# A change to a kernel

A Trainium2 kernel in raw Bass. Each change is traced through the code before it is run; then its result is given, and at the end why.

## The inputs

From the reference program:

~~~python
kernel_name = 'mk_decoder_postln_d2_seqx_r4_7a1782'
~~~

The reference program's inputs, by name, type and shape:

~~~text
x: float32 [32, 100, 256]
ctx_1024: float32 [32, 361, 256]
L0_attn_Wq: float32 [256, 512]
L0_attn_bq: float32 [512]
L0_attn_Wk: float32 [256, 512]
L0_attn_bk: float32 [512]
L0_attn_Wv: float32 [256, 512]
L0_attn_bv: float32 [512]
L0_attn_Wo: float32 [512, 256]
L0_attn_bo: float32 [256]
L0_xattn_Wq_c: float32 [256, 256]
L0_xattn_bq_c: float32 [256]
L0_xattn_Wk_s: float32 [256, 256]
L0_xattn_bk_s: float32 [256]
L0_xattn_Wv_s: float32 [256, 256]
L0_xattn_bv_s: float32 [256]
L0_xattn_Wq_s: float32 [256, 256]
L0_xattn_bq_s: float32 [256]
L0_xattn_Wk_c: float32 [256, 256]
L0_xattn_bk_c: float32 [256]
L0_xattn_Wv_c: float32 [256, 256]
L0_xattn_bv_c: float32 [256]
L0_xattn_Wg: float32 [256, 512]
L0_xattn_bg: float32 [256]
L0_ffn_gate_w: float32 [256, 64]
L0_ffn_gate_b: float32 [64]
L0_ffn_w1: float32 [64, 256, 1024]
L0_ffn_b1: float32 [64, 1024]
L0_ffn_w2: float32 [64, 1024, 256]
L0_ffn_b2: float32 [64, 256]
L1_attn_W_kqv: float32 [256, 768]
L1_attn_m: float32 [16, 1, 1]
L1_xattn_Wq: float32 [256, 256]
L1_xattn_bq: float32 [256]
L1_xattn_Wk: float32 [256, 256]
L1_xattn_bk: float32 [256]
L1_xattn_Wv: float32 [256, 256]
L1_xattn_bv: float32 [256]
L1_xattn_Wo: float32 [256, 256]
L1_xattn_bo: float32 [256]
L1_xattn_rel_k_table: float32 [65, 16]
L1_xattn_rel_v_table: float32 [65, 16]
L1_ffn_w_gate: float32 [768, 256]
L1_ffn_w_up: float32 [768, 256]
L1_ffn_w_down: float32 [256, 768]
~~~

## The kernel

This version passes the check below. Parts that the changes do not touch are left out, as marked.

~~~python
from contextlib import ExitStack
import concourse.bass as bass
from concourse import mybir
F32 = mybir.dt.float32
U32 = mybir.dt.uint32
ALU = mybir.AluOpType
ACT = mybir.ActivationFunctionType
AX = mybir.AxisListType
P = 128
LN_EPS = 1e-5
ROUND = 12582912.0
TINY = 1e-12
# ... lines 13 to 20 left out
    def sb(self, name, shape, dt=F32):
        return self.ctx.enter_context(self.nc.sbuf_tensor(f"{self.stage}_{name}", shape, dt))
    def ps(self, name, shape, dt=F32):
        return self.ctx.enter_context(self.nc.psum_tensor(f"{self.stage}_{name}", shape, dt))
    def sem(self, name):
        self.sems.append(self.nc.alloc_semaphore(name=f"{self.stage}_{name}"))
        return self.sems[-1]
class Chain:
    def __init__(self, eng, sem, per):
        self.eng, self.sem, self.per, self.n, self.turn = eng, sem, per, 0, 0
    def start(self, turn):
        self.turn, self.n = turn, 0
# ... lines 33 to 38 left out
def at(x, i):
    v = x[:, bass.ds(i, 1)]
    return v.rearrange("p a b -> p (a b)") if len(v.shape) == 3 else v.rearrange("p a b c -> p (a b) c")
class Turn:
    def __init__(self, i, parity, half):
        self.i, self.parity, self.half = i, parity, half
# ... lines 45 to 47 left out
    def within(self, n):
        return not isinstance(self.i, int) or 0 <= self.i < n
def turns(eng, body, first, loop_from, loop_to, last):
    for i in range(first, loop_from):
        body(Turn(i, i % 2, i // 2))
    with eng.Fori(0, (loop_to - loop_from) // 2) as j:
        for k in range(2):
            i = loop_from + k
            body(Turn(2 * j + i, i % 2, j + i // 2))
    for i in range(loop_to, last):
        body(Turn(i, i % 2, i // 2))
class Round:
# ... lines 60 to 64 left out
    def half(self, n):
        return self.round * (self.period // n) + self.phase // n
    def within(self, n):
        return not isinstance(self.i, int) or 0 <= self.i < n
# ... lines 69 to 79 left out
    S, B, _ = stats.shape
# ... lines 81 to 109 left out
def linear_attention(nc, io, keep):
    B, S, D = io["x"].shape
    E = io["L0_attn_Wq"].shape[1]
    KC, EC = D // P, E // P
    G = 4
    TURNS = B // G
    N = G * S
    y_nat = keep["y"]
    with ExitStack() as ctx:
# ... lines 119 to 130 left out
        xT = m.sb("xT", [P, 2, KC, N])
# ... lines 132 to 137 left out
        den = m.sb("den", [S, G])
# ... lines 139 to 339 left out
def mutual_attention(nc, io, keep):
    B, S, D = io["x"].shape
    L = io["ctx_1024"].shape[1]
    KC = D // P
# ... lines 344 to 346 left out
    SCALE = float(D) ** -0.5
    y_nat, mean, rstd = keep["y"], keep["mean"], keep["rstd"]
    with ExitStack() as ctx:
# ... lines 350 to 366 left out
        ctx_T = m.sb("ctx_T", [P, 2, KC, L])
        xn = m.sb("xn", [S, 2, D])
        xT = m.sb("xT", [P, KC, S])
# ... lines 370 to 417 left out
        s_ctx = [m.sem(f"context{v}_loaded") for v in range(2)]
        s_xn = m.sem("rows_normalised")
# ... lines 420 to 536 left out
        def _(dve):
# ... lines 538 to 553 left out
            def turn(t):
                prev, b, nxt = t + -1, t, t + 1
                if nxt.within(B):
                    for n, out in enumerate((xn[:, nxt.parity, :], at(y_nat, nxt.i))):
                        last = nc.vector.tensor_scalar(out, at(y_nat, nxt.i), mean[:, bass.ds(nxt.i, 1)],
                                                       rstd[:, bass.ds(nxt.i, 1)], ALU.subtract, ALU.mult)
                        last.then_inc((s_xn, s_xn_kept)[n], 1)
# ... lines 561 to 565 left out
                if nxt.within(B):
# ... lines 567 to 574 left out
                    nc.vector.tensor_scalar(nmx1[:], mx1[:], -SCALE, None, ALU.mult).then_inc(s_mx1, 1)
# ... lines 576 to 578 left out
                    nc.vector.tensor_scalar(nmx2[:], mx2[:], -SCALE, None, ALU.mult).then_inc(s_mx2, 1)
# ... lines 580 to 596 left out
                if prev.within(B):
                    dve.wait_ge(s_out, prev.i + 2)
                    dve.wait_ge(s_xn_kept, prev.i + 1)
                    nc.vector.tensor_tensor(at(y_nat, prev.i), ps_out, at(y_nat, prev.i), ALU.add).then_inc(s_sum, 1)
                    dve.wait_ge(s_sum, prev.i + 1)
                    nc.vector.bn_stats(at(keep["stats"], prev.i), at(y_nat, prev.i)).then_inc(s_stats, 1)
            turns(dve, turn, -1, 1, B - 1, B + 1)
        @block.tensor
        def _(pe):
            def mm(out, lhsT, rhs, k, n, start=None, stop=None):
                return nc.tensor.matmul(out, lhsT, rhs, start=(k == 0) if start is None else start,
                                        stop=(k == n - 1) if stop is None else stop)
# ... lines 609 to 626 left out
            pe.sem_inc(s_y, 2)
            pe.sem_inc(s_s2, 2)
            pe.sem_inc(s_p1T, 1)
            pe.sem_inc(s_t, 1)
            pe.sem_inc(s_out, 1)
            def turn(t):
                prev, b, nxt = t + -1, t, t + 1
                v, vn = b.parity, nxt.parity
                if nxt.within(B):
                    pe.wait_ge(s_xn, nxt.i + 1)
# ... lines 637 to 670 left out
                if nxt.within(B):
# ... lines 672 to 675 left out
                    pe.wait_ge(s_ctx[vn], 32 * nxt.half + 32)
# ... lines 677 to 679 left out
                    mm(ps_s1[0:S, 0:L], rows[:], sel_c[:], 1, 2).then_inc(s_s1, 1)
# ... lines 681 to 706 left out
def routed_ffn(nc, io, keep):
    B, S, D = io["x"].shape
    E, _, H = io["L0_ffn_w1"].shape
    KC, HC = D // P, H // P
    TOP, CAP = 3, P
    G = 4
    GROUPS = B // G
    FAR = 1 << 17
    y_nat, mean, rstd = keep["y"], keep["mean"], keep["rstd"]
    x_rows = nc.dram_tensor("moe_x_rows", (B * S + CAP, D), F32, kind="Internal").ap()
    y_rows = [nc.dram_tensor(f"moe_y_rows{v}", (B * S + CAP, D), F32, kind="Internal").ap() for v in range(2)]
    DEEP = 4
    table = nc.dram_tensor("moe_table", (CAP * E, 2), U32, kind="Internal").ap()
    with ExitStack() as ctx:
        m = Names(nc, ctx, "moe")
        ident = m.sb("ident", [P, P])
        before = m.sb("before", [S, S])
# ... lines 724 to 759 left out
        w2 = m.sb("w2", [P, DEEP, HC, D])
# ... lines 761 to 772 left out
        sem = m.sem
# ... lines 774 to 793 left out
        s_stats, s_took = sem("stats_ready"), sem("waits_taken")
        block = ctx.enter_context(nc.Block())
        @block.sync
        def _(sp):
# ... lines 798 to 805 left out
            sp.dma_start(y_rows[1][0:B * S].rearrange("(r p) d -> p r d", p=P),
                         zeros[:].unsqueeze(1).to_broadcast([P, B * S // P, D])).then_inc(s_spare, 16)
# ... lines 808 to 818 left out
            for e in range(DEEP):
                sp.dma_start(w1[:, e], io["L0_ffn_w1"][e].rearrange("(c p) h -> p c h", p=P)).then_inc(s_w1[e], 16)
                sp.dma_start(w2[:, e], io["L0_ffn_w2"][e].rearrange("(c p) d -> p c d", p=P)).then_inc(s_w2[e], 16)
                sp.dma_start(b2[:, e], io["L0_ffn_b2"][e].partition_broadcast(P)).then_inc(s_b2[e], 16)
            def keep_rows(g):
                sp.wait_ge(s_xg, g.i + 1)
                sp.sem_inc(s_took, 1)
# ... lines 826 to 841 left out
        def _(pool):
# ... lines 843 to 859 left out
            def route(g):
                v = g.parity
                pool.wait_ge(s_slots, g.i + 1)
                pool.sem_inc(s_took, 1)
# ... lines 864 to 874 left out
            def gather(t):
                v = t.parity
                pool.wait_ge(s_xeT, t.i + 1)
                pool.sem_inc(s_took, 1)
                nc.gpsimd.tensor_copy(place[:, v:v + 1], at(places, t.i)[:, 0:1]).then_inc(s_col, 1)
                pool.wait_ge(s_col, t.i + 1)
                pool.sem_inc(s_took, 1)
# ... lines 882 to 884 left out
            def add(t):
                v = t.parity
                if not isinstance(t.i, int) or t.i > 1:
                    pool.wait_ge(s_added[v], 16 * t.half)
                    pool.sem_inc(s_took, 1)
                nc.gpsimd.tensor_copy(place_out[:, v:v + 1], at(places, t.i)[:, 0:1]).then_inc(s_col_out, 1)
                pool.wait_ge(s_ye_sb, t.i + 3)
                pool.sem_inc(s_took, 1)
                pool.wait_ge(s_col_out, t.i + 1)
                pool.sem_inc(s_took, 1)
# ... lines 895 to 928 left out
        def _(pe):
            def mm(out, lhsT, rhs, k, n):
                return nc.tensor.matmul(out, lhsT, rhs, start=(k == 0), stop=(k == n - 1))
            pe.wait_ge(s_w, 16 * 3)
            pe.wait_ge(s_const, 10)
            pe.sem_inc(s_h, 4)
            pe.sem_inc(s_ye, 2)
            pe.sem_inc(s_xeT, 2)
# ... lines 937 to 965 left out
            def rowsT(e):
                v = e.phase % 2
                pe.wait_ge(s_xe[v], 16 * e.half(2) + 16)
# ... lines 969 to 998 left out
        def _(dve):
# ... lines 1000 to 1002 left out
            dve.sem_inc(s_ye_sb, 2)
            dve.sem_inc(s_yb, 2)
            dve.sem_inc(s_hot_pos, 1)
            dve.sem_inc(s_earlier, 1)
            def route(t):
                g, nxt, far = t, t + 1, t + 2
                if far.within(GROUPS):
                    if not isinstance(far.i, int) or far.i > 1:
                        dve.wait_ge(s_xg_out[far.parity], 32 * far.half)
# ... lines 1012 to 1016 left out
                if nxt.within(GROUPS):
# ... lines 1018 to 1022 left out
                    dve.sem_inc(s_took, 1)
# ... lines 1024 to 1027 left out
                    dve.sem_inc(s_took, 1)
# ... lines 1029 to 1045 left out
                if g.within(GROUPS):
# ... lines 1047 to 1056 left out
                    nc.vector.tensor_tensor(logit[:], top_v[:, v, :, 0:TOP],
                                            top_v[:, v, :, 0:1].to_broadcast([S, G, TOP]), ALU.subtract).then_inc(s_logit, 1)
# ... lines 1059 to 1065 left out
                    if not isinstance(g.i, int) or g.i > 1:
                        dve.wait_ge(s_scat[v], g.half * (16 * G * TOP))
                    nc.vector.tensor_copy(slot_u[:, v], slot[:])
                    nc.vector.tensor_copy(entry[:, v, :, :, 0], row_f[:].unsqueeze(2).to_broadcast([S, G, TOP]))
                    nc.vector.tensor_tensor(entry[:, v, :, :, 1].bitcast(F32), expd[:],
                                            recs[:].unsqueeze(2).to_broadcast([S, G, TOP]), ALU.mult).then_inc(s_slots, 1)
# ... lines 1072 to 1080 left out
            def expert(t):
# ... lines 1082 to 1089 left out
                if not isinstance(t.i, int) or t.i > 1:
                    dve.wait_ge(s_added[v], 16 * t.half(2))
# ... lines 1092 to 1096 left out
            for g in range(GROUPS):
# ... lines 1098 to 1101 left out
                for b in range(g * G, (g + 1) * G):
                    nc.vector.bn_stats(keep["stats"][:, b, :], y_nat[:, b, :]).then_inc(s_stats, 1)
# ... lines 1104 to 1114 left out
def causal_heads(nc, io, keep):
    B, S, D = io["x"].shape
    NH = io["L1_attn_m"].shape[0]
    HD = D // NH
    KC = D // P
    HC = NH // KC
# ... lines 1121 to 1123 left out
    HALF = NH // 2
    RING = 4
    SCALE = float(D) ** -0.5
    LOW = -1e30
    y_nat, mean, rstd = keep["y"], keep["mean"], keep["rstd"]
    with ExitStack() as ctx:
# ... lines 1130 to 1136 left out
        parity = m.sb("parity", [P, 2])
        ident = m.sb("ident", [P, P])
        xn = m.sb("xn", [S, RING, D])
        xT = m.sb("xT", [P, KC, S])
        qT = m.sb("qT", [P, KC, S])
# ... lines 1142 to 1163 left out
        sem = m.sem
        s_w, s_const, s_head, s_ones = sem("weights"), sem("constants"), sem("head_masks"), sem("values_preset")
        s_rel, s_bias, s_par = sem("distances"), sem("bias_table"), sem("parity_masks")
        s_xn, s_xT, s_xT_sb = sem("rows_normalised"), sem("xT_transposed"), sem("xT_stored")
        s_k, s_q, s_q_sb, s_k_sb = sem("k_projected"), sem("q_projected"), sem("q_stored"), sem("k_spread")
        s_v, s_v_sb = sem("values"), sem("values_stored")
        s_s, s_sc, s_mx = sem("scores"), sem("scores_biased"), sem("maxima")
# ... lines 1171 to 1183 left out
        def _(pool):
# ... lines 1185 to 1201 left out
            def turn(t):
                for h in range(2):
                    half = slice(h * HALF, (h + 1) * HALF)
# ... lines 1205 to 1210 left out
        def _(act):
            act.sem_inc(s_p, 2)
# ... lines 1213 to 1218 left out
            def weights(b, h):
                half = slice(h * HALF, (h + 1) * HALF)
                act.wait_ge(s_low, 2 * b.i + (h + 1))
                act.wait_ge(s_t, 2 * b.i + (h + 1))
                nc.scalar.activation(prob[:, half], low[:, half], ACT.Exp).then_inc(s_p, 1)
            def turn(t):
# ... lines 1225 to 1231 left out
                if far.within(B):
                    act.wait_ge(s_xT, far.i + 1)
                    nc.scalar.copy(xT[:], ps_xT).then_inc(s_xT_sb, 1)
# ... lines 1235 to 1243 left out
                if far.within(B):
                    act.wait_ge(s_q, far.i + 1)
                    nc.scalar.copy(qT[:], ps_q).then_inc(s_q_sb, 1)
# ... lines 1247 to 1253 left out
        def _(dve):
            dve.wait_ge(s_head, 3)
            nc.vector.reduce_sum(parity[:], in_head[:].rearrange("p (j e) -> p e j", e=2), AX.X).then_inc(s_par, 1)
            dve.sem_inc(s_att, 1)
            def biased(b, h):
                half = slice(h * HALF, (h + 1) * HALF)
                dve.wait_ge(s_s, b.i + 1)
# ... lines 1261 to 1267 left out
                nc.vector.reduce_max(mx[:, half], sc[:, half], AX.X).then_inc(s_mx, 1)
            def turn(t):
# ... lines 1270 to 1282 left out
                if prev.within(B):
                    dve.wait_ge(s_att, prev.i + 2)
                    nc.vector.tensor_tensor(at(y_nat, prev.i), att[:].rearrange("p h d -> p (h d)"),
                                            xn[:, prev.phase, :], ALU.add).then_inc(s_sum, 1)
                if far.within(B):
                    if not isinstance(far.i, int) or far.i >= RING:
                        dve.wait_ge(s_sum, far.i - (RING - 1))
                    nc.vector.tensor_scalar(xn[:, far.phase, :], at(y_nat, far.i), mean[:, bass.ds(far.i, 1)],
                                            rstd[:, bass.ds(far.i, 1)], ALU.subtract, ALU.mult).then_inc(s_xn, 1)
                if prev.within(B):
                    dve.wait_ge(s_sum, prev.i + 1)
                    nc.vector.bn_stats(at(keep["stats"], prev.i), at(y_nat, prev.i)).then_inc(s_stats, 1)
# ... lines 1295 to 1299 left out
        def _(pe):
            def mm(out, lhsT, rhs, k, n):
                return nc.tensor.matmul(out, lhsT, rhs, start=(k == 0), stop=(k == n - 1))
            pe.wait_ge(s_w, 32)
            pe.wait_ge(s_const, 3)
            pe.sem_inc(s_t, 2)
            def scores(b):
# ... lines 1307 to 1317 left out
                last.then_inc(s_s, 1)
# ... lines 1319 to 1350 left out
            def turn(t):
                prev, b, nxt, far = t + -1, t, t + 1, t + 2
                if nxt.within(B):
                    scores(nxt)
                    for k in range(KC):
                        last = mm(ps_v, xT[:, k, :], w[:, k, 2 * D:3 * D], k, KC)
                    last.then_inc(s_v, 1)
                if far.within(B):
                    pe.wait_ge(s_xn, far.i + 1)
                    for c in range(KC):
                        last = nc.tensor.transpose(ps_xT[:, c, :], xn[:, far.phase, c * P:(c + 1) * P], ident[0:S, 0:S])
# ... lines 1362 to 1379 left out
def relative_cross(nc, io, keep):
    B, S, D = io["x"].shape
    L = io["ctx_1024"].shape[1]
    N_REL, HD = io["L1_xattn_rel_k_table"].shape
    REACH = N_REL // 2
    ND = 2 * REACH
    NH = D // HD
    KC = D // P
    HC = NH // KC
# ... lines 1389 to 1391 left out
    NEAR = S + REACH - 1
    LEFT = S - 1 - REACH
    RW = NEAR + S - 1
    PW = REACH + NEAR
    FAR = LEFT + 1
    PAIRS = NH // 2
    QUAD = P // (2 * HD)
    GROUPS = NH // QUAD
    TILE = 2 * HD
    SCALE = float(HD) ** -0.5
    y_nat, mean, rstd = keep["y"], keep["mean"], keep["rstd"]
    r_rows = nc.dram_tensor("rel_scores", (2, S, NH, RW), F32, kind="Internal").ap()
    p_rows = nc.dram_tensor("rel_weights", (2, S, NH, PW), F32, kind="Internal").ap()
    with ExitStack() as ctx:
# ... lines 1406 to 1409 left out
        bo = m.sb("bo", [S, D])
        last_v = m.sb("last_v", [R, 1, HD])
        tabT = m.sb("tabT", [P, N_REL])
        tab_diff = m.sb("tab_diff", [P, ND])
        tabT_heads = m.sb("tabT_heads", [P, HC, ND])
# ... lines 1415 to 1419 left out
        in_head = m.sb("in_head", [P, HC])
        parity = m.sb("parity", [P, 2])
# ... lines 1422 to 1424 left out
        pick = m.sb("pick", [P, 2, P])
        swap = m.sb("swap", [P, 2, P])
        zeros = m.sb("zeros", [S, NH, RW - NEAR])
# ... lines 1428 to 1434 stand in the diff
        r_ext = m.sb("r_ext", [S, NH, NEAR])
        r_key = m.sb("r_key", [S, 2, NH, NEAR])
        nmx = m.sb("nmx", [S, NH])
# ... lines 1438 to 1440 left out
        by_dist = m.sb("by_dist", [S, NH, ND])
        distT = m.sb("distT", [P, PAIRS, S])
# ... lines 1443 to 1451 left out
        sem = m.sem
        s_w, s_const, s_head, s_zero = sem("weights"), sem("constants"), sem("head_masks"), sem("zeros_in_dram")
        s_tab, s_ready = sem("table_steps"), sem("tables_ready")
        s_ctx = [sem(f"context{v}_loaded") for v in range(2)]
        s_xn = sem("rows_normalised")
        s_job, s_job_sb = sem("banks_filled"), [sem(f"bank{v}_emptied") for v in range(2)]
# ... lines 1458 to 1464 stand in the diff
                                             sem("far_summed"))
        s_stats, s_took = sem("stats_ready"), sem("waits_taken")
# ... lines 1467 to 1474 stand in the diff
        def bank(what):
# ... lines 1476 to 1492 stand in the diff
            n = NUMBER[what]
            eng.wait_ge(s_job_sb[n % 2], before(t, n, n % 2) + 1)
        def job(t, place):
            n = PLACES[place]
# ... lines 1497 to 1503 stand in the diff
        def group_before(t, g):
            return (t, g - 2) if g >= 2 else (t + -1, GROUPS + g - 2)
        @block.sync
        def _(sp):
            for n, tile in w.items():
                sp.dma_start(tile[:], io["L1_xattn_" + n].rearrange("(c p) d -> p c d", p=P)).then_inc(s_w, 16)
            for n, tile in cols.items():
                sp.dma_start(tile[:], io[f"L1_xattn_{n}_cols"]).then_inc(s_w, 16)
            sp.dma_start(bv[:], io["L1_xattn_bv"].partition_broadcast(R)).then_inc(s_w, 16)
            sp.dma_start(bo[:], io["L1_xattn_bo"].partition_broadcast(S)).then_inc(s_w, 16)
            sp.dma_start(last_v[:, 0, :], io["L1_xattn_rel_v_table"][N_REL - 1].partition_broadcast(R)).then_inc(s_w, 16)
            sp.dma_start(tab_v_last[:], io["L1_xattn_rel_v_table"][N_REL - 1].partition_broadcast(P)).then_inc(s_w, 16)
            for h in range(HC):
                sp.dma_start(tabT[h * HD:(h + 1) * HD, :], io["L1_xattn_rel_k_tableT"]).then_inc(s_w, 16)
            for h in range(2):
                sp.dma_start(tab_v[h * ND:(h + 1) * ND, :], io["L1_xattn_rel_v_table"][0:ND]).then_inc(s_w, 16)
            sp.wait_ge(s_const, 4)
            for v in range(2):
                sp.dma_start(r_rows[v, :, :, NEAR:RW], zeros[:]).then_inc(s_zero, 16)
                sp.dma_start(p_rows[v, :, :, 0:REACH], zeros[:, :, 0:REACH]).then_inc(s_zero, 16)
            sp.wait_ge(s_zero, 64)
            def store(b, g):
                sp.wait_ge(s_p, GROUPS * b.i + (g + 2))
# ... lines 1527 to 1542 stand in the diff
                        wait_filled(sp, t + -1, "d1")
                    sp.dma_start(by_dist[:], bass.AP(p_rows.tensor, p_rows[v].offset,
# ... lines 1545 to 1566 stand in the diff
            nc.gpsimd.memset(ident[:], 1.0).then_inc(s_const, 1)
            nc.gpsimd.memset(beyond[:], 1.0).then_inc(s_const, 1)
            nc.gpsimd.memset(zeros[:], 0.0).then_inc(s_const, 1)
            nc.gpsimd.memset(vals[:], 1.0).then_inc(s_const, 1)
# ... lines 1571 to 1575 left out
                                        fill=0.0, base=HD - 2 * HD * e, channel_multiplier=-1).then_inc(s_const, 1)
            nc.gpsimd.affine_select(out=ident[:], in_=ident[:], pattern=[[1, P]], compare_op=ALU.is_equal,
                                    fill=0.0, base=0, channel_multiplier=-1).then_inc(s_const, 1)
            nc.gpsimd.affine_select(out=beyond[:], in_=beyond[:], pattern=[[-1, FAR]], compare_op=ALU.is_ge,
# ... lines 1580 to 1586 stand in the diff
                        pool.wait_ge(s_far_sum, prev.i)
# ... lines 1588 to 1605 stand in the diff
            act.wait_ge(s_ready, 1)
            act.sem_inc(s_p, 1)
            def empty(t, place):
# ... lines 1609 to 1612 left out
                if what == "xT":
                    nc.scalar.copy(xT[:], two(what)).then_inc(s_job_sb[n % 2], 1)
                elif what in ("r0", "r1"):
                    h = int(what[1])
                    if h == 0 and (not isinstance(b.i, int) or b.i > 0):
                        act.wait_ge(s_rout, 16 * b.i)
                    nc.scalar.copy(r_ext[:, h * HC:(h + 1) * HC, LEFT:NEAR],
                                   bank(what)[0:S, 0:HC * ND].rearrange("p (h r) -> p h r", h=HC)).then_inc(s_job_sb[n % 2], 1)
                elif what in ("d0", "d1"):
                    h = int(what[1])
                    nc.scalar.copy(distT[:, h * PAIRS // 2:(h + 1) * PAIRS // 2, :], bank(what)[:, 0:PAIRS // 2 * S].rearrange(
                        "p (n s) -> p n s", n=PAIRS // 2)).then_inc(s_job_sb[n % 2], 1)
# ... lines 1625 to 1636 left out
            def weights(t, g, k):
                if not t.within(B):
                    return
                act.wait_ge(s_neg, PAIRS * t.i + (2 * g + k + 1))
# ... lines 1641 to 1649 left out
            def turn(t):
                for g in range(GROUPS):
# ... lines 1652 to 1655 left out
                    empty(t, 4 * g + 1)
                    transposed(pt, pg, 1)
                    weights(t, g, 1)
# ... lines 1659 to 1665 stand in the diff
            tab.start(0)
            dve.wait_ge(s_w, 16 * (4 + 2 + 4 + HC + 2))
            dve.wait_ge(s_head, 3)
            dve.wait_ge(s_const, 10)
            nc.vector.tensor_scalar(k_bias[:], cols["bk"][:], tabT[:, ND:ND + 1], None, ALU.add)
            nc.vector.tensor_scalar(bq_scaled[:], cols["bq"][:], SCALE, None, ALU.mult)
            tab(nc.vector.reduce_sum(parity[:], in_head[:].rearrange("p (j e) -> p e j", e=2), AX.X))
            tab(nc.vector.tensor_scalar(tab_diff[:], tabT[:, 0:ND], tabT[:, ND:ND + 1], None, ALU.subtract))
            tab(nc.vector.tensor_tensor(tabT_heads[:].rearrange("p (e j) r -> p e j r", e=2),
                                        tab_diff[:].unsqueeze(1).unsqueeze(1).to_broadcast([P, 2, QUAD, ND]),
                                        in_head[:].rearrange("p (j e) -> p e j", e=2).unsqueeze(3).to_broadcast([P, 2, QUAD, ND]),
                                        ALU.mult))
            tab(nc.vector.tensor_tensor(v_bias[:], bv[:].rearrange("p (h d) -> p h d", h=NH),
                                        last_v[:, 0:1, :].to_broadcast([R, NH, HD]), ALU.add))
            tab(nc.vector.tensor_tensor(tab_v[:], tab_v[:], tab_v_last[:], ALU.subtract))
            for q in range(QUAD):
                for i in range(2):
                    at_ = TILE * (2 * (q % 2) + i) + HD * (q // 2)
                    nc.vector.tensor_copy(tab_v_wide[i * ND:(i + 1) * ND, q, at_:at_ + HD], tab_v[i * ND:(i + 1) * ND, :])
# ... lines 1685 to 1688 left out
            def empty(t, place):
                n, what, b = job(t, place)
                if what is None or what in ON_ACT:
# ... lines 1692 to 1698 stand in the diff
                    c = int(what[1])
                    if c == 0 and (not isinstance(b.i, int) or b.i > 1):
                        dve.wait_ge(s_pv, GROUPS * (b.i - 1))
                    halves = vals[:, b.parity, c].rearrange("p (k e) (x d) -> p k (e x) d", e=2, x=2)[:, :, 0:4:3, :]
                    nc.vector.tensor_tensor(halves, bank(what)[0:R, 0:D].rearrange("p (k e d) -> p k e d", k=PAIRS, e=2),
                                            v_bias[:].rearrange("p (k e) d -> p k e d", e=2), ALU.add).then_inc(s_job_sb[n % 2], 1)
                elif what == "den":
                    nc.vector.reciprocal(rec[:], two(what)).then_inc(s_job_sb[n % 2], 1)
                elif what == "w2":
                    wait_emptied(dve, t, "den")
                    nc.vector.tensor_tensor(attT[:], two(what), rec[:], ALU.mult).then_inc(s_job_sb[n % 2], 1)
                elif what == "out":
                    dve.wait_ge(s_xb, b.i + 1)
                    nc.vector.tensor_tensor(at(y_nat, b.i), bank(what)[0:S, 0:D], at(y_nat, b.i), ALU.add).then_inc(s_job_sb[n % 2], 1)
                    wait_emptied(dve, t, what)
                    nc.vector.bn_stats(at(keep["stats"], b.i), at(y_nat, b.i)).then_inc(s_stats, 1)
            def maxima(t, g, k):
                if not t.within(B):
# ... lines 1717 to 1723 stand in the diff
                nc.vector.tensor_tensor(bank[:, :, 0:NEAR], bank[:, :, 0:NEAR], r_key[:, t.parity, two, :],
                                        ALU.add).then_inc(s_add, 1)
                dve.wait_ge(s_add, n + 1)
                nc.vector.tensor_reduce(nmx[:, two], bank[:, :, 0:L], AX.X, ALU.max, negate=True).then_inc(s_neg, 1)
            def normalise(b):
                if not b.within(B):
                    return
                if not isinstance(b.i, int) or b.i > 0:
                    dve.wait_ge(s_xb, b.i)
                nc.vector.tensor_scalar(xn[:], at(y_nat, b.i), mean[:, bass.ds(b.i, 1)],
# ... lines 1734 to 1741 stand in the diff
                    if g == 1 and prev.within(B):
                        dve.wait_ge(s_pv, GROUPS * prev.i + GROUPS)
                        nc.vector.tensor_copy(raw[:], ps_raw).then_inc(s_att, 1)
                    for k in range(4):
                        empty(t, 4 * g + k)
                    if g == 1 and prev.within(B):
# ... lines 1748 to 1755 stand in the diff
                return nc.tensor.matmul(out, lhsT, rhs, start=(k == 0), stop=(k == n - 1))
            pe.wait_ge(s_ready, 1)
            def fill(t, place):
# ... lines 1759 to 1765 left out
                if what == "xT":
                    pe.wait_ge(s_xn, b.i + 1)
                    for c in range(KC):
                        last = nc.tensor.transpose(two(what)[:, c, :], xn[:, c * P:(c + 1) * P], ident[0:S, 0:S])
                elif what == "q":
                    wait_emptied(pe, t, "xT")
                    for c in range(KC):
                        for k in range(KC):
                            last = mm(two(what)[:, c, :], w["Wq"][:, k, c * P:(c + 1) * P], xT[:, k, :], k, KC)
# ... lines 1775 to 1781 stand in the diff
                        pe.wait_ge(s_ctx[b.parity], 16 * b.half + 16)
                    for k in range(KC):
                        last = mm(out[:, 0:L], w["Wk"][:, k, c * P:(c + 1) * P], ctx_T[:, b.parity, k, :], k, KC)
                elif what in ("v0", "v1", "v2"):
                    c = int(what[1])
                    for k in range(KC):
                        last = mm(out[0:R, 0:D], ctx_T[:, b.parity, k, c * STEP:c * STEP + R], w["Wv"][:, k, :], k, KC)
                elif what in ("d0", "d1"):
                    h = int(what[1])
                    pe.wait_ge(s_far_sum, b.i + 1)
                    for k in range(PAIRS // 2):
                        p = h * (PAIRS // 2) + k
                        last = nc.tensor.transpose(out[:, k * S:(k + 1) * S], by_dist[:, 2 * p:2 * p + 2, :].rearrange("p h r -> p (h r)"),
                                                   ident[0:S, 0:S])
                elif what == "den":
                    pe.wait_ge(s_att, b.i + 1)
                    for e in range(2):
                        last = mm(two(what), swap[:, e, :], raw[:].rearrange("p (c e) s -> p e c s", e=2)[:, e], e, 2)
                elif what == "w2":
                    for e in range(2):
                        nc.tensor.matmul(two(what), pick[:, e, :], raw[:].rearrange("p (c e) s -> p e c s", e=2)[:, e],
                                         start=(e == 0), stop=False)
                    wait_emptied(pe, t, "d1")
                    for q in range(QUAD):
                        last = nc.tensor.matmul(two(what), tab_v_wide[:, q, :],
                                                distT[:].rearrange("p (c q) s -> p q c s", c=KC)[:, q],
                                                start=False, stop=(q == QUAD - 1))
                else:
                    wait_emptied(pe, t, "w2")
                    for k in range(KC):
                        last = mm(out[0:S, 0:D], attT[:, k, :], w["Wo"][:, k, :], k, KC)
                last.then_inc(s_job, 1)
            def scores(t, g):
# ... lines 1815 to 1817 left out
                if g == 0:
                    pe.wait_ge(s_qh, t.i + 1)
                    wait_emptied(pe, t + -1, "k1")
                for j in range(QUAD):
                    rows = slice(j * TILE, (j + 1) * TILE)
                    last = mm(ps_s[0:S, j, 0:L], q_par[rows, t.parity, g % 2, g // 2, :], kT[rows, t.parity, g // 2, :], 0, 1)
                    if j % 2:
                        last.then_inc(s_s, 1)
# ... lines 1826 to 1837 left out
            def sums(pt, pg):
                if not pt.within(B):
                    return
                if pg == 0:
                    wait_emptied(pe, pt + -1, "v2")
# ... lines 1843 to 1845 left out
                for c in range(CH):
                    r = R if c == CH - 1 else STEP
                    for j in range(QUAD):
                        last = mm(ps_raw[j * TILE:(j + 1) * TILE, pg, :], vals[0:r, pt.parity, c, head_of(pg, j), :],
                                  probT[0:r, pg % 2, c, j, :], c, CH)
                last.then_inc(s_pv, 1)
            def turn(t):
                for g in range(GROUPS):
# ... lines 1854 to 1857 left out
                    weightsT(pt, pg, 0)
                    fill(t, 4 * g + 1)
                    weightsT(pt, pg, 1)
# ... lines 1861 to 1867 stand in the diff
    top = m.sb(f"{tag}_top", [parts, 1])
    all_top = m.sb(f"{tag}_all_top", [parts, 1])
    s_top, s_all, s_scale, s_inv = (m.sem(f"{tag}_{n}") for n in ("top", "all_top", "scaled", "inverted"))
# ... lines 1871 to 1883 left out
def quantised_ffn(nc, io, keep):
    B, S, D = io["x"].shape
    I = io["L1_ffn_w_up"].shape[0]
    BLOCK = 32
    KC, IC = D // P, I // P
    G = 4
    GROUPS = B // G
    N = G * S
    y_nat, mean, rstd = keep["y"], keep["mean"], keep["rstd"]
    up_rows = nc.dram_tensor("ffn_up", (GROUPS, P, IC, N), F32, kind="Internal").ap()
    with ExitStack() as outer:
# ... lines 1895 to 1903 left out
        with ExitStack() as ctx:
# ... lines 1905 to 1973 left out
            def _(act):
                act.wait_ge(s_shift, 1)
                with act.Fori(0, GROUPS) as g:
                    for q in range(G):
                        b = g * G + q
                        nc.scalar.activation(at(y_nat, b), at(y_nat, b), ACT.Identity, bias=shift[:, bass.ds(b, 1)],
                                             scale=rstd[:, bass.ds(b, 1)]).then_inc(s_x, 1)
# ... lines 1981 to 1984 left out
        with ExitStack() as ctx:
# ... lines 1986 to 1997 left out
            NH = 2 * IC
# ... lines 1999 to 2023 left out
            def _(act):
# ... lines 2025 to 2028 left out
                def turn(t):
                    if not t.within(GROUPS):
                        storeT(t + 1)
                    if t.within(GROUPS):
                        for n in range(NH):
# ... lines 2034 to 2037 left out
                            if n == 0 and (not isinstance(t.i, int) or t.i > 1):
                                act.wait_ge(s_up[t.parity], 16 * t.half)
# ... lines 2040 to 2043 left out
            def _(sp):
                def turn(t):
                    sp.wait_ge(s_h_sb, NH * t.i + IC)
                    sp.dma_start(up_rows[bass.ds(t.i, 1)].rearrange("g p c n -> p (g c) n"), up[:, t.parity]).then_inc(s_up[t.parity], 16)
# ... lines 2048 to 2079 left out
        with ExitStack() as ctx:
# ... lines 2081 to 2087 left out
            s_r, s_q, s_s, s_sr, s_sq = (m.sem(n) for n in (
# ... lines 2089 to 2094 left out
            def _(act):
                act.wait_ge(s_const, 3)
                def turn(t):
                    nxt, v = t + 1, t.parity
                    if t.within(GROUPS):
# ... lines 2100 to 2102 left out
                        nc.scalar.activation(sig[:, v], gate_q[:, v], ACT.Sigmoid).then_inc(s_s, 1)
# ... lines 2104 to 2106 left out
                    if t.within(GROUPS):
                        act.wait_ge(s_s, t.i + 1)
# ... lines 2109 to 2134 left out
        with ExitStack() as ctx:
# ... lines 2136 to 2145 left out
            def _(sp):
                def turn(t):
                    if not isinstance(t.i, int) or t.i > 1:
                        sp.wait_ge(s_o, t.i - 1)
                    sp.dma_start(up[:, t.parity], up_rows[bass.ds(t.i, 1)].rearrange("g p c n -> p (g c) n")).then_inc(s_up[t.parity], 16)
                turns(sp, turn, 0, 2, GROUPS, GROUPS)
            @block.scalar
            def _(act):
                act.wait_ge(s_const, 2)
                def turn(t):
                    v = t.parity
                    act.wait_ge(s_up[v], 16 * t.half + 16)
# ... lines 2158 to 2183 left out
        with ExitStack() as ctx:
# ... lines 2185 to 2202 left out
            def _(dve):
# ... lines 2204 to 2210 left out
                def turn(t):
                    if (t + 1).within(GROUPS):
                        quantise(t + 1)
                    if t.within(GROUPS):
                        for q in range(G):
                            b = t.i * G + q
                            dve.wait_ge(s_y, b + 1)
                            nc.vector.tensor_tensor(at(y_nat, b), at(y_nat, b), ps_y[0:S, q, 0:D], ALU.subtract).then_inc(s_sum, 1)
                            dve.wait_ge(s_sum, b + 1)
                            nc.vector.bn_stats(at(keep["stats"], b), at(y_nat, b)).then_inc(s_stats, 1)
# ... lines 2221 to 2235 left out
    B, S, D = io["x"].shape
# ... lines 2237 to 2252 left out
def store(nc, keep, out):
    S, B, D = keep["y"].shape
    with ExitStack() as ctx:
        m = Names(nc, ctx, "out")
        s_norm, s_out = m.sem("rows_normalised"), m.sem("stored")
        block = ctx.enter_context(nc.Block())
        part = 8
        @block.vector
        def _(dve):
            with dve.Fori(0, B) as b:
                nc.vector.tensor_scalar(at(keep["y"], b), at(keep["y"], b), keep["mean"][:, bass.ds(b, 1)],
                                        keep["rstd"][:, bass.ds(b, 1)], ALU.subtract, ALU.mult).then_inc(s_norm, 1)
        @block.sync
        def _(sp):
            for b in range(0, B, part):
                sp.wait_ge(s_norm, b + part)
                sp.dma_start(out[b:b + part].rearrange("b s d -> s b d"), keep["y"][:, b:b + part, :]).then_inc(s_out, 16)
            sp.wait_ge(s_out, 16 * (B // part))
# ... lines 2271 to 2308 left out
    arrays, io = {}, {}
# ... lines 2310 to 2312 left out
        io[n] = nc.dram_tensor(f"in_{n}", v.shape, _mybir.dt.from_np(v.dtype), kind="ExternalInput").ap()
# ... lines 2314 to 2317 left out
~~~

## The check

Each version is built for the chip and then run in the instruction-level simulator with its race detector on. The run must end, and the outputs must be finite and agree with the reference within bounds. A version can fail by a data race, a semaphore race, a deadlock, NaN or inf, wrong values, a read of memory that it has not written, or a refusal by the build. The simulator fills memory that was never written with NaN and refuses most reads of bytes that still belong to an earlier tile.

## Change 1, to the kernel above

~~~diff
--- before.py
+++ after.py
@@ -1428,7 +1428,7 @@
         ctx_T = m.sb("ctx_T", [P, 2, KC, L])
         xn = m.sb("xn", [S, D])
         xT = m.sb("xT", [P, KC, S])
-        qT = m.sb("qT", [P, KC, S])
+        qT = m.sb("qT", [P, 2, KC, S])
         q_par = m.sb("q_par", [P, 2, 2, KC, S])
         kT = m.sb("kT", [P, 2, KC, L])
         vals = m.sb("vals", [R, 2, CH, NH, TILE])
@@ -1458,7 +1458,7 @@
         s_xb = sem("residual_ready")
         s_qh = sem("queries_spread")
         s_rpad = sem("distances_padded")
-        s_rout, s_rkey = sem("distances_in_dram"), sem("distances_by_key")
+        s_rout, s_rkey = sem("distances_in_dram"), [sem(f"distances_by_key{v}") for v in range(2)]
         s_s, s_add, s_neg, s_p = sem("scores"), sem("scores_added"), sem("maxima_negated"), sem("weights_ready")
         s_t, s_t_sb, s_pv, s_att = sem("weights_transposed"), sem("weightsT_stored"), sem("values_summed"), sem("sums_kept")
         s_pout, s_pdist, s_far, s_far_sum = (sem("weights_in_dram"), sem("weights_by_distance"), sem("far_masked"),
@@ -1467,8 +1467,9 @@
         block = ctx.enter_context(nc.Block())
         def head_of(g, j):
             return (g // 2) * HC + 2 * j + g % 2
-        JOBS = [("next", "xT"), ("next", "k0"), ("next", "q"), ("next", "k1"), ("next", "r0"), ("next", "v0"),
-                ("next", "r1"), ("next", "v1"), ("last", "den"), ("last", "d0"), ("last", "d1"), ("last", "w2"),
+        AHEAD = {"after": 2, "next": 1, "last": -1}
+        JOBS = [("after", "xT"), ("next", "k0"), ("after", "q"), ("next", "k1"), ("after", "r0"), ("next", "v0"),
+                ("after", "r1"), ("next", "v1"), ("last", "den"), ("last", "d0"), ("last", "d1"), ("last", "w2"),
                 ("next", "v2"), ("last", "out")]
         PLACES = [0, 1, 2, 3, 4, 5, 6, None, 7, 8, 9, 10, 11, 12, None, 13]
         NUMBER = {what: n for n, (_, what) in enumerate(JOBS)}
@@ -1476,17 +1477,15 @@
             return ps_m[:, NUMBER[what] % 2]
         def two(what):
             return bank(what)[:, 0:KC * S].rearrange("p (c s) -> p c s", c=KC)
-        def share(n, v, *kinds):
-            return sum(who in kinds and v in (None, k % 2) for k, (who, _) in enumerate(JOBS[:n]))
+        def share(n, v, kind):
+            return sum(who == kind and v in (None, k % 2) for k, (who, _) in enumerate(JOBS[:n]))
         def before(t, n, v=None):
-            nj, both = len(JOBS), ("next", "last")
-            nexts = share(nj, v, "next")
-            if isinstance(t.i, int) and t.i <= 0:
-                return (t.i + 1) * nexts + share(n, v, "next")
-            if isinstance(t.i, int) and t.i >= B - 1:
-                return (2 * nexts + (B - 2) * share(nj, v, *both) + (t.i - (B - 1)) * share(nj, v, "last")
-                        + share(n, v, "last"))
-            return 2 * nexts + (t.i - 1) * share(nj, v, *both) + share(n, v, *both)
+            nj = len(JOBS)
+            if isinstance(t.i, int):
+                return sum(share(nj, v, kind) * min(max(t.i + ahead, 0), B) + ((t + ahead).within(B) and share(n, v, kind))
+                           for kind, ahead in AHEAD.items())
+            return (t.i * sum(share(nj, v, kind) for kind in AHEAD)
+                    + sum(share(nj, v, kind) * ahead + share(n, v, kind) for kind, ahead in AHEAD.items()))
         def wait_filled(eng, t, what):
             eng.wait_ge(s_job, before(t, NUMBER[what]) + 1)
         def wait_emptied(eng, t, what):
@@ -1497,7 +1496,7 @@
             if n is None:
                 return None, None, None
             who, what = JOBS[n]
-            b = t + 1 if who == "next" else t + -1
+            b = t + AHEAD[who]
             return (n, what, b) if b.within(B) else (None, None, None)
         def group(t, g):
             return (t, g - 1) if g >= 1 else (t + -1, GROUPS - 1)
@@ -1527,16 +1526,24 @@
                 sp.dma_start(p_rows[b.parity, :, QUAD * g:QUAD * (g + 1), REACH:PW],
                              prob[:, b.parity, QUAD * g:QUAD * (g + 1), 0:NEAR]).then_inc(s_pout, 16)
             def turn(t):
-                b, nxt, prev = t, t + 1, t + -1
+                b, nxt, prev, after = t, t + 1, t + -1, t + 2
+                if prev.within(B):
+                    store(prev, GROUPS - 1)
+                if after.within(B):
+                    if not isinstance(after.i, int) or after.i > 1:
+                        wait_filled(sp, t + -1, "v2")
+                    sp.sem_inc(s_took, 1)
+                    sp.dma_start(ctx_T[:, after.parity], io["ctxT"].rearrange("b (c p) l -> p b c l", p=P)[
+                        :, bass.ds(after.i, 1)].rearrange("p b c l -> p (b c) l")).then_inc(s_ctx[after.parity], 16)
                 if nxt.within(B):
+                    sp.wait_ge(s_rout, 16 * nxt.i + 16)
+                    sp.sem_inc(s_took, 1)
                     if not isinstance(nxt.i, int) or nxt.i > 1:
-                        wait_filled(sp, t + -2, "v2")
-                    sp.sem_inc(s_took, 1)
-                    sp.dma_start(ctx_T[:, nxt.parity], io["ctxT"].rearrange("b (c p) l -> p b c l", p=P)[
-                        :, bass.ds(nxt.i, 1)].rearrange("p b c l -> p (b c) l")).then_inc(s_ctx[nxt.parity], 16)
+                        sp.wait_ge(s_add, PAIRS * (nxt.i - 1))
+                    sp.dma_start(r_key[:, nxt.parity], bass.AP(r_rows.tensor, r_rows[nxt.parity].offset + (S - 1),
+                                                   [[NH * RW - 1, S], [RW, NH], [1, NEAR]])).then_inc(s_rkey[nxt.parity], 16)
                 if prev.within(B):
                     v = prev.parity
-                    store(prev, GROUPS - 1)
                     sp.wait_ge(s_pout, 16 * GROUPS * prev.i + 16 * GROUPS)
                     sp.sem_inc(s_took, 1)
                     if not isinstance(prev.i, int) or prev.i > 0:
@@ -1545,22 +1552,16 @@
                                                      [[NH * PW + 1, S], [PW, NH], [1, ND]])).then_inc(s_pdist, 16)
                 if b.within(B):
                     store(b, 0)
-                if nxt.within(B):
-                    v = nxt.parity
-                    sp.wait_ge(s_rpad, nxt.i + 1)
-                    sp.dma_start(r_rows[v, :, :, 0:NEAR], r_ext[:]).then_inc(s_rout, 16)
+                if after.within(B):
+                    if not isinstance(after.i, int) or after.i > 1:
+                        sp.wait_ge(s_rkey[after.parity], 16 * after.half)
+                        sp.sem_inc(s_took, 1)
+                    sp.wait_ge(s_rpad, after.i + 1)
+                    sp.dma_start(r_rows[after.parity, :, :, 0:NEAR], r_ext[:]).then_inc(s_rout, 16)
                 if b.within(B):
                     store(b, 1)
-                if nxt.within(B):
-                    sp.wait_ge(s_rout, 16 * nxt.i + 16)
-                    sp.sem_inc(s_took, 1)
-                    if not isinstance(nxt.i, int) or nxt.i > 1:
-                        sp.wait_ge(s_add, PAIRS * (nxt.i - 1))
-                    sp.dma_start(r_key[:, nxt.parity], bass.AP(r_rows.tensor, r_rows[nxt.parity].offset + (S - 1),
-                                                   [[NH * RW - 1, S], [RW, NH], [1, NEAR]])).then_inc(s_rkey, 16)
-                if b.within(B):
                     store(b, 2)
-            turns(sp, turn, -1, 3, B - 1, B + 1)
+            turns(sp, turn, -2, 3, B - 3, B + 1)
         @block.gpsimd
         def _(pool):
             head_masks(nc, pool, in_head, s_head)
@@ -1580,7 +1581,7 @@
                                     fill=0.0, base=-REACH, channel_multiplier=1).then_inc(s_const, 1)
             pool.wait_ge(s_ready, 1)
             def turn(t):
-                nxt, prev = t + 1, t + -1
+                nxt, prev, after = t + 1, t + -1, t + 2
                 if prev.within(B):
                     pool.wait_ge(s_p, GROUPS * prev.i + (GROUPS + 1))
                     if not isinstance(prev.i, int) or prev.i > 0:
@@ -1588,18 +1589,21 @@
                     nc.gpsimd.tensor_tensor(far[:], prob[:, prev.parity, :, 0:FAR],
                                             beyond[:].unsqueeze(1).to_broadcast([S, NH, FAR]), ALU.mult).then_inc(s_far, 1)
                 if nxt.within(B):
-                    wait_emptied(pool, t, "q")
+                    wait_emptied(pool, t + -1, "q")
+                    if not isinstance(nxt.i, int) or nxt.i > 1:
+                        pool.wait_ge(s_s, PAIRS * (nxt.i - 1))
                     nc.gpsimd.tensor_tensor(q_par[:, nxt.parity].rearrange("p e c s -> p e (c s)"),
-                                            qT[:].rearrange("p c s -> p (c s)").unsqueeze(1).to_broadcast([P, 2, KC * S]),
+                                            qT[:, nxt.parity].rearrange("p c s -> p (c s)").unsqueeze(1).to_broadcast([P, 2, KC * S]),
                                             parity[:].unsqueeze(2).to_broadcast([P, 2, KC * S]), ALU.mult).then_inc(s_qh, 1)
+                if after.within(B):
                     wait_emptied(pool, t, "r1")
                     pool.sem_inc(s_took, 1)
                     nc.gpsimd.tensor_copy(r_ext[:, :, 0:LEFT], r_ext[:, :, LEFT:LEFT + 1].to_broadcast([S, NH, LEFT])
                                           ).then_inc(s_rpad, 1)
-                    pool.wait_ge(s_xn, nxt.i + 1)
+                    pool.wait_ge(s_xn, after.i + 1)
                     pool.sem_inc(s_took, 1)
-                    nc.gpsimd.tensor_tensor(at(y_nat, nxt.i), xn[:], bo[:], ALU.add).then_inc(s_xb, 1)
-            turns(pool, turn, -1, 3, B - 1, B + 1)
+                    nc.gpsimd.tensor_tensor(at(y_nat, after.i), xn[:], bo[:], ALU.add).then_inc(s_xb, 1)
+            turns(pool, turn, -2, 3, B - 3, B + 1)
         ON_ACT = ("xT", "r0", "r1", "k0", "k1", "d0", "d1")
         @block.scalar
         def _(act):
@@ -1659,7 +1663,7 @@
                     empty(t, 4 * g + 2)
                     transposed(pt, pg, 2)
                     empty(t, 4 * g + 3)
-            turns(act, turn, -1, 3, B - 1, B + 1)
+            turns(act, turn, -2, 3, B - 3, B + 1)
         @block.vector
         def _(dve):
             tab = Chain(dve, s_tab, 5)
@@ -1692,7 +1696,9 @@
                     return
                 wait_filled(dve, t, what)
                 if what == "q":
-                    nc.vector.scalar_tensor_tensor(out=qT[:], in0=two(what), scalar=SCALE,
+                    if not isinstance(b.i, int) or b.i > 1:
+                        dve.wait_ge(s_qh, b.i - 1)
+                    nc.vector.scalar_tensor_tensor(out=qT[:, b.parity], in0=two(what), scalar=SCALE,
                                                    in1=bq_scaled[:].unsqueeze(2).to_broadcast([P, KC, S]),
                                                    op0=ALU.mult, op1=ALU.add).then_inc(s_job_sb[n % 2], 1)
                 elif what in ("v0", "v1", "v2"):
@@ -1717,7 +1723,7 @@
                     return
                 n = PAIRS * t.i + (2 * g + k)
                 if g == 0 and k == 0:
-                    dve.wait_ge(s_rkey, 16 * t.i + 16)
+                    dve.wait_ge(s_rkey[t.parity], 16 * t.half + 16)
                 bank = ps_s[0:S, 2 * k:2 * k + 2]
                 two = slice(QUAD * g + 2 * k, QUAD * g + 2 * k + 2)
                 dve.wait_ge(s_s, n + 1)
@@ -1734,8 +1740,8 @@
                                         rstd[:, bass.ds(b.i, 1)], ALU.subtract, ALU.mult).then_inc(s_xn, 1)
             def turn(t):
                 prev = t + -1
-                if isinstance(t.i, int) and t.i < 0:
-                    normalise(t + 1)
+                if isinstance(t.i, int) and t.i == -2:
+                    normalise(t + 2)
                 for g in range(GROUPS):
                     maxima(t, g, 0)
                     maxima(t, g, 1)
@@ -1748,8 +1754,8 @@
                         dve.wait_ge(s_far, prev.i + 1)
                         dve.wait_ge(s_pdist, 16 * prev.i + 16)
                         nc.vector.reduce_sum(by_dist[:, :, 0], far[:], AX.X).then_inc(s_far_sum, 1)
-                normalise(t + 2)
-            turns(dve, turn, -1, 3, B - 3, B + 1)
+                normalise(t + 3)
+            turns(dve, turn, -2, 3, B - 3, B + 1)
         @block.tensor
         def _(pe):
             def mm(out, lhsT, rhs, k, n):
@@ -1775,7 +1781,7 @@
                 elif what in ("r0", "r1"):
                     if what == "r0":
                         wait_emptied(pe, t, "q")
-                    last = mm(out[0:S, 0:HC * ND], qT[:, int(what[1]), :], tabT_heads[:].rearrange("p h r -> p (h r)"), 0, 1)
+                    last = mm(out[0:S, 0:HC * ND], qT[:, b.parity, int(what[1]), :], tabT_heads[:].rearrange("p h r -> p (h r)"), 0, 1)
                 elif what in ("k0", "k1"):
                     c = int(what[1])
                     if c == 0:
@@ -1861,7 +1867,7 @@
                     fill(t, 4 * g + 2)
                     weightsT(pt, pg, 2)
                     fill(t, 4 * g + 3)
-            turns(pe, turn, -1, 3, B - 1, B + 1)
+            turns(pe, turn, -2, 3, B - 3, B + 1)
         finish_norm(nc, m, block, keep, s_stats)
 QMAX = 2.0 ** 15 - 1.0
 def global_scale(nc, m, block, maxima, n_sem, sem_done, parts, scale, inverse, tag):
~~~

### Trace

1. Hunks in order.
- `qT` gains a parity axis.
- `s_rkey` becomes two semaphores.
- `AHEAD` moves the jobs xT, q, r0 and r1 to "after", two batches ahead.
- `share` and `before` are rewritten, and `job` uses `AHEAD`.
- The sync turn is reordered: ctx_T load for `after`, r_key load for `nxt` early, r_rows store for `after`.
- The gpsimd turn splits `nxt` (q_par) from `after` (r_ext, y_nat).
- The DVE q job waits on `s_qh`, maxima waits on `s_rkey[t.parity]`, and normalise runs at t+3.
- PE r0/r1 read `qT[:, b.parity, ...]`.
- All five engines run turns(-2, 3, B-3, B+1).

2. Does `before` count jobs correctly? Per turn there are 4 "after", 5 "next" and 5 "last" jobs. For an int t the full turns before t hold clamp(t+ahead, 0, B) of each kind, plus this turn's part when it is within.
- For v2 of turn -1 (n=12), after gives 4*1+4, next gives 0+4 and last gives 0. That is 12, so the wait is 13. Turn -2 fills 4 jobs and turn -1 fills xT,k0,q,k1,r0,v0,r1,v1,v2, whose ninth is v2: 13.
- At t=3 the dynamic form gives 3*14 + 8+5-5 = 50, and the int form gives 4*5+5*4+5*2 = 50.
- Dynamic turns run from 3 to B-4. The oldest reference is t-1=2, where every kind is in range. `after` reaches B-2 and `normalise(t + 3)` reaches B-1. An even B makes the trip count B-6 even, as the old DVE loop already needed.
- At t=B, "after" is min(B+2,B)=B plus False, so the sum is sound.

3. Bank order of ps_m. xT, q, r0 and r1 are all on bank 0, as before. In turn -2 only these four run, each on the bank of its predecessor. `wait_emptied(pe, t, "xT")` guards q and `wait_emptied(pe, t, "q")` guards r0. The r1 guard, and the general free-bank wait, stand in the left-out head of `fill`, which takes its counts from `before`; step 2 shows those counts hold.

4. qT with two slots. At turn t DVE writes slot (t+2)%2. The slot's earlier readers are the gpsimd q_par for batch t and the PE r0/r1 of batch t.
- `dve.wait_ge(s_qh, b.i - 1)` with b=t+2 asks for t+1 increments, that is, batches 0 through t. For b=2 it is 1, which is batch 0.
- The PE readers ran in turn t-2, before the q matmuls of turn t. Matmuls complete in program order by the Trainium skill's TensorE page, and `wait_filled` covers q.
- The gpsimd reader waits `wait_emptied(pool, t + -1, "q")`: turn t-1 handles batch t+1, which is `nxt`. At t=-1 that is turn -2, batch 0.
- Shapes: `qT[:, parity]` is [P,KC,S], and the r0 stationary operand is [P,S]. SBUF growth is one KC*S row.

5. q_par. The pool writes slot (t+1)%2, last read by the scores of batch t-1. `pool.wait_ge(s_s, PAIRS * (nxt.i - 1))` is PAIRS*t, which covers batches 0..t-1. PE reads after `s_qh >= t+1`, reached in pool turn t-1. Could this be a cycle? Pool turn t-1 waits only for the scores of batch t-2, so PE can reach scores(t,0).

6. xn, a single buffer. Turn -2 runs normalise(0), then normalise(1) at its end; turn t ends with normalise(t+3). The overwrite waits `s_xb >= b.i`. The pool increment for batch b-1 comes after `wait_emptied(pool, t, "r1")` with t=b-3, so that batch's transposes of xn have finished, and the pool add has itself read xn. At b=1, `s_xb >= 1` needs r1 of turn -2, whose DVE part (q) lies earlier in the same DVE turn. No cycle arises.

7. r_ext and r_rows. ACT r0 in turn t waits `s_rout >= 16*(t+2)`: batches 0..t+1 are stored, the last in sync turn t-1. The pool pads after r1. Sync waits `s_rpad >= after.i+1`, then stores into r_rows[t%2].
- Its earlier reader is the r_key load of batch t. `s_rkey[after.parity] >= 16*after.half` equals 16*(t.half+1), the full count for batch t.
- Is `s_rout` shared by two DMAs in flight? Turn t waits 16*(t+1)+16 before issuing the next store, so only one is.

8. r_key. The load of batch t+1 waits for its own store, issued in sync turn t-1 (for batch 0, in turn -2). It also waits `s_add >= PAIRS*t`, so batch t-1 has left the slot. DVE waits `s_rkey[t.parity] >= 16*t.half+16`. Both parity loads may be in flight together, but each has its own semaphore, so partial DMA counts cannot mix. That is the one-semaphore-per-slot rule of the Trainium skill's DMA page.

9. ctx_T. In turn t slot t%2 is refilled for batch t+2. Its last readers are k0..v2 of batch t in PE turn t-1, and `wait_filled(sp, t + -1, "v2")` covers them. Turns -2 and -1 load batches 0 and 1 without a wait, into unused slots. PE k0 in turn t+1 waits on `s_ctx[b.parity]`.

10. Weight stores. store(prev,3) now leads the turn, and the `s_pout` wait for all four groups still comes before store(b,0), so the cumulative count is exact. by_dist waits for d1 of turn t-1. p_rows[b.parity] was last read for batch b-2, and d1 of that batch followed `s_far_sum`, which followed `s_pdist`.

11. Deadlock across the sync order. Could the early waits stall the turn? Sync turn t, up to the by_dist load, needs s_p of batch t-1, v2 and d1 of turn t-1, s_add of batch t-1 and sync's own store; all belong to turn t-1.
- DVE at g=1 of turn t then gets `s_pdist` for t-1.
- store(b,0) needs maxima(t,0), whose r_key was issued in sync turn t-1.
- The r_rows store needs the pool pad of turn t, after r1 at place 6. PE before that place needs nothing from sync later than the by_dist load.
- ACT r0 of turn t needs sync turn t-1 only up to its r_rows store, hence store(t-1,0), which ACT fed earlier.
- At t=B only `prev` work remains.

12. y_nat. The pool writes batch t+2 after `s_xn`, so normalise has read it. The out job waits `s_xb >= b.i+1`. Batches t+3 and t-1 are other columns.

13. Weighing. Every moved producer has a matching wait and no cycle was found. The riskiest new access is the DVE write of `qT[:, b.parity]`, closed by `dve.wait_ge(s_qh, b.i - 1)`. Next is the r_rows refill, closed by the wait on `s_rkey[after.parity]`. Left-out lines that name `s_rkey` or `qT` would remain a small risk. The forecast is a pass.

Verdict before the run: it passes the check (chance of passing: 86 in 100).

### Result

The version passed the check. It also gave the right result on a Trainium2 chip.

## Why change 1 passed

A near version failed with a semaphore race:

~~~text
SemaphoreRace: SP (I-5316) increments semaphore 116:rel_distances_by_key from 16 to 32 and is not ordered after DVE (I-6496)'s wait for it >= 16, which can be met by SP (I-5308) (incremented it to 16) and also by this update: on hardware the wait may pass after either.
~~~

From that version to this one:

~~~diff
--- before.py
+++ after.py
@@ -1459,5 +1459,5 @@
         s_qh = sem("queries_spread")
         s_rpad = sem("distances_padded")
-        s_rout, s_rkey = sem("distances_in_dram"), sem("distances_by_key")
+        s_rout, s_rkey = sem("distances_in_dram"), [sem(f"distances_by_key{v}") for v in range(2)]
         s_s, s_add, s_neg, s_p = sem("scores"), sem("scores_added"), sem("maxima_negated"), sem("weights_ready")
         s_t, s_t_sb, s_pv, s_att = sem("weights_transposed"), sem("weightsT_stored"), sem("values_summed"), sem("sums_kept")
@@ -1542,5 +1542,5 @@
                         sp.wait_ge(s_add, PAIRS * (nxt.i - 1))
                     sp.dma_start(r_key[:, nxt.parity], bass.AP(r_rows.tensor, r_rows[nxt.parity].offset + (S - 1),
-                                                   [[NH * RW - 1, S], [RW, NH], [1, NEAR]])).then_inc(s_rkey, 16)
+                                                   [[NH * RW - 1, S], [RW, NH], [1, NEAR]])).then_inc(s_rkey[nxt.parity], 16)
                 if prev.within(B):
                     v = prev.parity
@@ -1555,5 +1555,5 @@
                 if after.within(B):
                     if not isinstance(after.i, int) or after.i > 1:
-                        sp.wait_ge(s_rkey, 16 * after.i - 16)
+                        sp.wait_ge(s_rkey[after.parity], 16 * after.half)
                         sp.sem_inc(s_took, 1)
                     sp.wait_ge(s_rpad, after.i + 1)
@@ -1724,5 +1724,5 @@
                 n = PAIRS * t.i + (2 * g + k)
                 if g == 0 and k == 0:
-                    dve.wait_ge(s_rkey, 16 * t.i + 16)
+                    dve.wait_ge(s_rkey[t.parity], 16 * t.half + 16)
                 bank = ps_s[0:S, 2 * k:2 * k + 2]
                 two = slice(QUAD * g + 2 * k, QUAD * g + 2 * k + 2)
~~~

The likeliest break is the `r_key` load, which moves ahead of `store(b, 0)`. In sync turn t it loads batch t+1 after `sp.wait_ge(s_add, PAIRS * (nxt.i - 1))`, which shows only that DVE finished the `r_key` adds of batches 0 to t-1. DVE's wait for batch t may still be pending.

The near version counted both loads on one `s_rkey`. The message's SP I-5308 raises it to 16 and SP I-5316 to 32, unordered after DVE I-6496's wait for 16. These are likely the loads of batches 0 and 1; for batch 1 the `s_add` wait is skipped.

Here `.then_inc(s_rkey[nxt.parity], 16)` and `dve.wait_ge(s_rkey[t.parity], 16 * t.half + 16)` separate them. The next increment on a slot's semaphore, for batch t+2, follows `s_add >= PAIRS * (t + 1)`, hence DVE's wait for batch t. Sync's own wait, `16 * after.half`, stands on the same queue before that load.

The old kernel could share one semaphore: its load followed `store(b, 1)`, whose `s_p` wait implied DVE had begun batch b.

The message gives the checker's rule. The Trainium skill's DMA page gives the chip reason: two in-flight DMAs' partial increments can meet one count. The near version on a chip: not run.

The trace in hindsight. Step 8 decided it: "each has its own semaphore, so partial DMA counts cannot mix". It did not spell out that the `s_add` wait orders a slot's next increment after DVE's previous wait.

Step 5 is false in "waits only for the scores of batch t-2". Before `q_par`, pool turn t-1 also waits on `s_p` for batch t-2, on `s_far_sum` (when that batch is above 0), and on `q` of turn t-2. These are earlier work, so its no-cycle finding stands.

Step 3 rested on the left-out head of `fill`; step 13 left a doubt about hidden lines naming `s_rkey` or `qT`. The simulator pass settles both for the checker, and the chip run gave the right result.

To carry over. When a DMA load is moved earlier so that two loads can be in flight, check whether the later load's increment is ordered after the consumer's wait for the earlier one, or after the increments which that wait counted. If neither holds, add a wait that makes one of them hold, or give each in-flight slot its own semaphore, with its counts recomputed per slot.
